# A change to a kernel

A Trainium2 kernel in Tile. Each change is traced through the code before it is run; then its result is given, and at the end why.

## The kernel

This version passes the check below. Parts that the changes do not touch are left out, as marked.

~~~python
from contextlib import ExitStack
from functools import partial
from itertools import chain
import concourse.bass as bass
import concourse.tile as tile
from concourse import mybir
from concourse._compat import with_exitstack
from concourse.hw_specs import get_activation_tables
from concourse.masks import make_identity
F32 = mybir.dt.float32
F32R = mybir.dt.float32r
AF = mybir.ActivationFunctionType
ALU = mybir.AluOpType
AX = mybir.AxisListType
PSUM = bass.MemoryType.PSUM
DRAM = bass.MemoryType.DRAM
@with_exitstack
def conv_preact_kernel(
    ctx: ExitStack,
    tc: tile.TileContext,
    x: bass.AP,
    conv_wt: bass.AP,
# ... lines 23 to 29 left out
):
    nc = tc.nc
    B, C, H, W = x.shape
    G = 8
    GC = C // G
    P = 128
    NH = H // P
    K = 5
    KK = K * K
    NL = C * KK
    PAD = K // 2
    HP = H + 2 * PAD
    NS = 8
    EPS = 1e-5
    SW = 32
    NST = W // SW
    SP = SW + 2 * PAD
    CI = 8
    CX = 128
    JG = 4
    LAG = 1
    RP = P + 2
    CT = (W + 2) * RP
    QC = 4
    QW = W // (P // QC)
    QG = 4
    RT = 2
    NT = P // (RT * C)
    RD = RT + 2
    RU = 16
    SA = 3
    XA = 5
    NU = H // RU
    LAG1 = 2
    const = ctx.enter_context(tc.tile_pool(name="const", bufs=1))
    dram = ctx.enter_context(tc.tile_pool(name="dram", bufs=1, space=DRAM))
    hs = [dram.tile([NST, HP, C, SP], F32, name=f"hs{b}") for b in range(B)]
    hst = [[dram.tile([C, CT], F32, name=f"hst{b}_{h}") for h in range(NH)] for b in range(B)]
    hsl = [[dram.tile([C, 2, CT], F32, name=f"hsl{b}_{h}") for h in range(NH)] for b in range(B)]
    CP = H * W + 1024
    x1s = [dram.tile([C, CP], F32, name=f"x1s{b}") for b in range(B)]
    sls = [dram.tile([C, CP], F32, name=f"sls{b}") for b in range(B)]
    ones = const.tile([P, P], F32, name="ones")
    nc.vector.memset(ones, 1.0 / P)
    mhalf = const.tile([P, G], F32, name="mhalf")
    nc.vector.memset(mhalf, -0.5)
    ub = const.tile([P, 1], F32, name="ub")
    ubrow = const.tile([1, C, NS], F32, name="ubrow")
    for s in range(NS):
        nc.vector.memset(ubrow[:, :, s : s + 1], 3.5 - s)
    ident = const.tile([P, P], F32, name="ident")
    make_identity(nc, ident)
    sel = const.tile([C, C, NS], F32, name="sel")
    nc.vector.tensor_copy(sel, ident[0:C, 0:C].unsqueeze(2).to_broadcast([C, C, NS]))
    onec = const.tile([P, 1], F32, name="onec")
    nc.vector.memset(onec, 1.0)
    flag = const.tile([1, 1], mybir.dt.int32, name="flag")
    gsel_sb = const.tile([P, G], F32, name="gsel_sb")
    nc.sync.dma_start(gsel_sb, gsel)
    bias_sb = const.tile([P, 1], F32, name="bias_sb")
    nc.sync.dma_start(bias_sb[0 : 6 * C], bias_w)
    nc.sync.dma_start(bias_sb[6 * C : P], bias_w[0 : P - 6 * C])
    wm = const.tile([P, K, C, K], F32, name="wm")
    KT = 6 * C + 1
    wn = const.tile([KT, K, C, K], F32R, name="wn")
    wt = const.tile([P, RD, 3, RT, C], F32, name="wt")
    nc.gpsimd.memset(wt, 0.0)
    ws = const.tile([RD * C, 3, RT, C], F32, name="ws")
    nc.gpsimd.memset(ws, 0.0)
    zrow = const.tile([C, W], F32, name="zrow")
    nc.gpsimd.memset(zrow, 0.0)
    edge = const.tile([P, 5], F32, name="edge")
    stat1 = ctx.enter_context(tc.tile_pool(name="stat1", bufs=1))
    st1 = [const.tile([P, G, NH * (W // CX), 6], F32, name=f"st1_{b}") for b in range(B)]
    def group_stats(pool, psum, st, name):
        mv = pool.tile([P, G, 2], F32, name=f"mv_{name}", tag="mv")
        for g in range(G):
            nc.vector.bn_aggr(mv[:, g, :], st[:, g].rearrange("p n s -> p (n s)"))
        mps = psum.tile([P, G], F32, name=f"mps_{name}", tag="qp")
        nc.tensor.matmul(mps, lhsT=ones, rhs=mv[:, :, 0], start=True, stop=True)
        mean = pool.tile([P, G], F32, name=f"mean_{name}", tag="mean")
        nc.vector.tensor_copy(mean, mps)
        d = pool.tile([P, G], F32, name=f"d_{name}", tag="d")
        nc.vector.tensor_sub(d, mv[:, :, 0], mean)
        nc.vector.tensor_mul(d, d, d)
        nc.vector.tensor_add(d, d, mv[:, :, 1])
        vps = psum.tile([P, G], F32, name=f"vps_{name}", tag="qp")
        nc.tensor.matmul(vps, lhsT=ones, rhs=d, start=True, stop=True)
        var = pool.tile([P, G], F32, name=f"var_{name}", tag="var")
        nc.vector.tensor_scalar(var, vps, EPS, None, ALU.add)
        rstd = pool.tile([P, G], F32, name=f"rstd_{name}", tag="rstd")
        nc.gpsimd.tensor_tensor(rstd, var, mhalf, ALU.pow)
        return mean, rstd
    def spline(f, t, r1, s2, s1):
        nc.scalar.activation(r1, t, AF.Relu, bias=1.0, scale=-1.0)
        nc.scalar.activation(s2, t, AF.Square, bias=2.0, scale=-1.0)
        nc.scalar.activation(s1, r1, AF.Square, scale=2.0)
        nc.vector.tensor_scalar(t, t, 2.0, 2.0, ALU.min, ALU.subtract)
        nc.vector.tensor_mul(s2, s2, t)
        nc.vector.tensor_mul(s1, s1, r1)
        nc.vector.tensor_add(f, s2, s1)
    def scales(b, psum):
        def small(n, name):
            return stat1.tile([P, n], F32, name=f"{name}_{b}", tag=name)
        mv = stat1.tile([P, G, 2], F32, name=f"mv_{b}", tag="mv")
        for g in range(G):
            nc.vector.bn_aggr(mv[:, g, :], st1[b][:, g].rearrange("p n s -> p (n s)"))
        yield
        ps = psum()[:, 0:G]
        nc.tensor.matmul(ps, lhsT=ones, rhs=mv[:, :, 0], start=True, stop=True)
        yield
        mean, d, rstd = small(G, "mean"), small(G, "d"), small(G, "rstd")
        q = stat1.tile([P, 6], F32, name=f"q_{b}", tag=f"q{b}")
        nc.vector.tensor_sub(d, mv[:, :, 0], ps)
        nc.vector.tensor_mul(mean, gsel_sb, ps)
        nc.vector.reduce_sum(q[:, 1:2], mean, AX.X)
        yield
        nc.scalar.activation(d, d, AF.Square)
        yield
        ps = psum()[:, 0:G]
        nc.tensor.matmul(ps, lhsT=ones, rhs=d, start=True, stop=False)
        nc.tensor.matmul(ps, lhsT=ones, rhs=mv[:, :, 1], start=False, stop=True)
        yield
        nc.vector.tensor_scalar(rstd, ps, EPS, None, ALU.add)
        yield
        nc.gpsimd.tensor_tensor(rstd, rstd, mhalf, ALU.pow)
        nc.gpsimd.tensor_mul(rstd, rstd, gsel_sb)
        yield
        nc.vector.reduce_sum(q[:, 0:1], rstd, AX.X)
        nc.vector.tensor_scalar(q[:, 1:2], q[:, 1:2], q[:, 0:1], -1.0, ALU.mult, ALU.mult)
        for k in range(2):
            nc.vector.tensor_scalar(q[:, 2 + k : 3 + k], q[:, k : k + 1], 2.5, None, ALU.mult)
        yield
        ps = psum()[:, 0:2]
        nc.tensor.matmul(
            ps, lhsT=sel.rearrange("p c s -> p (c s)"), rhs=q[0:C, 2:4], start=True, stop=True
        )
        yield
        nc.vector.tensor_copy(q[:, 4:5], ps[:, 0:1])
        nc.vector.tensor_add(q[:, 5:6], ps[:, 1:2], ub)
        sc[b] = tuple(q[:, k : k + 1] for k in (0, 1, 4, 5))
        yield
    sc = {}
    nrm = [const.tile([P, 2, G], F32, name=f"nrm{b}") for b in range(B)]
    NIM = 3
    def norm_tiles(prep):
        xps = [prep.tile([P, QC, W + 2 * PAD], F32, name=f"xp{h}", bufs=1) for h in range(NH)]
        tts, his, los = [
            [prep.tile([P, NH, QG, RP], d, name=f"{v}{n}", bufs=1) for n in range(2)]
            for v, d in (("tt", F32), ("hi", F32R), ("lo", F32R))
        ]
        for t in (*tts, *xps):
            nc.gpsimd.memset(t, 0.0)
        for t in (*his, *los):
            nc.gpsimd.memset(t.bitcast(F32), 0.0)
        return prep, xps, tts, his, los
    zero = const.tile([PAD * C, max(RP, NST * SP)], F32, name="zero")
    nc.vector.memset(zero, 0.0)
    zpad = const.tile([P, QC, PAD], F32, name="zpad")
    nc.vector.memset(zpad, 0.0)
    def normalize(b, ptr, tiles, held=None, copier=None):
        prep, xps, tts, his, los = tiles
        copier = copier or nc.scalar.copy
        for e in (0, HP - PAD):
            for r in range(PAD):
                nc.sync.dma_start(
                    hs[b][:, e + r].rearrange("s c w -> c s w"),
                    zero[0:C, 0 : NST * SP].rearrange("c (s w) -> c s w", s=NST),
                )
        for h in range(NH):
            for w in (0, (W + 1) * RP):
                nc.sync.dma_start(hst[b][h][:, w : w + RP], zero[0:C, 0:RP])
                nc.sync.dma_start(
                    hsl[b][h][:, :, w : w + RP].rearrange("c t r -> (c t) r"), zero[:, 0:RP]
                )
        moves = []
        def move():
            for f in [f for i, f in moves if i <= 0]:
                f()
            moves[:] = [(i - 1, f) for i, f in moves if i > 0]
        def load(q, h):
            if held is None and q < C // QC:
                nc.sync.dma_start(
                    xps[h][:, :, PAD : PAD + W],
                    x[b, q * QC : (q + 1) * QC, h * P : (h + 1) * P, :].rearrange(
                        "c p w -> p c w"),
                )
        def put_rows(q, h, hsp):
            r0 = PAD + h * P
            nc.sync.dma_start(
                hs[b][:, r0 : r0 + P, q * QC : (q + 1) * QC, :].rearrange(
                    "s r c w -> r s (c w)"),
                hsp.rearrange("p s c w -> p s (c w)"),
            )
        def put_columns(q, n):
            g0 = n * QG
            for h in range(NH):
                for to, ti, t in ((hst, 0, tts[n]), (hsl, 0, his[n]), (hsl, 1, los[n])):
                    d = to[b][h]
                    m = 2 if to is hsl else 1
                    t = t if t.dtype == F32 else t.bitcast(F32)
                    nc.sync.dma_start(
                        bass.AP(
                            tensor=d.tensor,
                            offset=d.offset + q * QC * m * CT + ti * CT + (1 + g0) * RP,
                            ap=[[QW * RP, W // QW], [m * CT, QC], [1, QG * RP]],
                        ),
                        t[:, h].rearrange("p g r -> p (g r)"),
                    )
        def border(t):
            nc.scalar.copy(t[:, 1, :, 0:1], t[:, 0, :, P : P + 1])
            nc.scalar.copy(t[:, 0, :, RP - 1 :], t[:, 1, :, 1:2])
        hts = {}
        def rows(q):
            for h in range(NH):
                xp = xps[h] if held is None else held[h][:, q * QC : (q + 1) * QC]
                hsp = prep.tile([P, NST, QC, SP], F32, name=f"hsp{b}_{q}_{h}", tag="hsp")
                ht = prep.tile([P, QW, W // QW, QC], F32, name=f"ht{b}_{q}_{h}", tag=f"ht{h}")
                hts[q, h] = ht
                for k in range(QC // GC):
                    g = q * (QC // GC) + k
                    kc = slice(k * GC, (k + 1) * GC)
                    how = dict(scale=nrm[b][:, 0, g : g + 1], bias=nrm[b][:, 1, g : g + 1])
                    nc.scalar.activation(
                        hsp[:, :, kc, :].rearrange("p s c w -> p c s w"),
                        bass.AP(
                            tensor=xp.tensor, offset=xp.offset + k * GC * (W + 2 * PAD),
                            ap=[xp.ap[0], [W + 2 * PAD, GC], [SW, NST], [1, SP]],
                        ),
                        AF.Identity, **how,
                    )
                    if k == QC // GC - 1:
                        nc.scalar.copy(hsp[:, 0, :, 0:PAD], zpad)
                        nc.scalar.copy(hsp[:, NST - 1, :, PAD + SW :], zpad)
                        moves.append((4, partial(put_rows, q, h, hsp)))
                    yield
                    nc.scalar.activation(
                        ht[:, :, :, kc].rearrange("p g w c -> p c w g"),
                        xp[:, kc, PAD : PAD + W].rearrange("p c (w g) -> p c w g", g=QW),
                        AF.Identity, **how,
                    )
                    if k == QC // GC - 1:
                        moves.append((4, partial(load, q + 1, h)))
                    yield
        def columns(q, n, h):
            tp = ptr.tile([P, QG, P], F32, name=f"tp{b}_{q}_{n}_{h}", tag="tp")
            def copy(t, to):
                to(t[:, h, :, 1 : 1 + P], tp)
                if h == 0:
                    to(t[:, 1, :, 0:1], tp[:, :, P - 1 :])
                else:
                    to(t[:, 0, :, RP - 1 :], tp[:, :, 0:1])
            for k in range(QG):
                nc.tensor.transpose(
                    tp[:, k, :], hts[q, h][:, n * QG + k].rearrange("p w c -> p (w c)"), ident
                )
            yield
# ... lines 287 to 289 left out
            nc.vector.tensor_sub(
                los[n][:, h, :, 1 : 1 + P], tp, his[n][:, h, :, 1 : 1 + P].bitcast(F32)
            )
            if h == NH - 1:
                moves.append((5, partial(border, los[n])))
                moves.append((9, partial(put_columns, q, n)))
            yield
            yield
# ... lines 298 to 302 left out
        for _ in rows(0):
# ... lines 304 to 320 left out
    with tc.tile_pool(name="prep0", bufs=2) as prep, tc.tile_pool(
        name="pre", bufs=1
    ) as pre, tc.tile_pool(
        name="xin", bufs=3
    ) as xin, tc.tile_pool(name="stat", bufs=2) as stat, tc.tile_pool(
        name="pstat", bufs=1, space=PSUM
    ) as pstat, tc.tile_pool(name="ptr0", bufs=3, space=PSUM) as ptr0:
        tiles = norm_tiles(prep)
        held = [pre.tile([P, C, W + 2 * PAD], F32, name=f"held{h}") for h in range(NH)]
        def load_x(n):
            b, h = divmod(n, NH)
            if b == 0:
                t = held[h][:, :, PAD : PAD + W]
                nc.gpsimd.memset(held[h][:, :, 0:PAD], 0.0)
                nc.gpsimd.memset(held[h][:, :, PAD + W :], 0.0)
            else:
                t = xin.tile([P, C, W], F32, name=f"xin_{n}", tag="xin")
            nc.sync.dma_start(t, x[b, :, h * P : (h + 1) * P, :].rearrange("c p w -> p c w"))
            return t
        loaded = [load_x(n) for n in range(5)]
        wr = pre.tile([P, NL], F32, name="wr")
# ... lines 342 to 346 left out
        wnr = pre.tile([KT, NL], F32, name="wnr")
# ... lines 348 to 357 left out
        sw = pre.tile([P, 3, 9, nm], F32, name="sw")
        ss = pre.tile([P, 3, 9, nm], F32, name="ss")
# ... lines 360 to 368 left out
        bw = pre.tile([nm, 9, nm], F32, name="bw")
        nc.sync.dma_start(bw, base_w)
        ups = pstat.tile([P, 1], F32, name="ups", tag="hps")
# ... lines 372 to 377 left out
        wps = pstat.tile([1, NL], F32, name="wps", tag="wps")
        def prepare0():
            def places(t):
                return t.rearrange("p (c m d) -> p m c d", c=C, m=K)
            wp = pre.tile([KT, K, C, K], F32, name="wp")
# ... lines 383 to 385 left out
            whi = pre.tile([KT, K, C, K], F32R, name="whi")
# ... lines 387 to 390 left out
            aw = pre.tile([P, 2, NL], F32, name="aw")
            nc.scalar.activation(aw[:, 0], wr, AF.Square)
            nc.scalar.activation(aw[0:KT, 1], wnr, AF.Square)
            times = pre.tile([KT, 1], F32, name="times")
# ... lines 395 to 399 left out
        def prepare1():
            nc.gpsimd.tensor_mul(sw, sw, ss)
            wc = pre.tile([P, 3, nm], F32, name="wc")
# ... lines 403 to 407 left out
            wb1 = pre.tile([nm, nm], F32, name="wb1")
# ... lines 409 to 416 left out
        hm = pre.tile([P, B * NH], F32, name="hm")
        xq = pre.tile([P, C, W], F32R, name="xq")
        idr = pre.tile([P, P], F32R, name="idr")
        nc.scalar.copy(idr, ident)
        ahead = iter(())
        for b in range(B):
            st = stat.tile([P, G, NH * (GC if b == 0 else 1), 6], F32, name=f"st0_{b}", tag=f"st0{min(b, 1)}")
            for hf in range(NH):
# ... lines 425 to 438 left out
                sq = pstat.tile([P, W], F32, name=f"sq_{n}", tag="sq")
# ... lines 440 to 450 left out
            ms = stat.tile([P, 2], F32, name=f"ms_{b}", tag="ms")
# ... lines 452 to 463 left out
            if b == 0:
                ahead = normalize(0, ptr0, tiles, held, nc.vector.tensor_copy)
                next(ahead)
        for _ in ahead:
            pass
        hm1 = pre.tile([P, 1], F32, name="hm1")
        nc.vector.tensor_reduce(hm1, hm, AX.X, ALU.max)
        hps = pstat.tile([1, P], F32, name="hps", tag="hps")
        nc.tensor.matmul(hps, lhsT=hm1, rhs=ident, start=True, stop=True)
        bd = pre.tile([1, 3], F32, name="bd")
        nc.vector.tensor_reduce(bd[:, 0:1], hps, AX.X, ALU.max)
        nc.vector.tensor_scalar(bd[:, 0:1], bd[:, 0:1], 9.0, 1.0, ALU.mult, ALU.add)
        nc.vector.tensor_reduce(bd[:, 1:2], wps, AX.X, ALU.max)
        nc.vector.tensor_mul(bd[:, 2:3], bd[:, 0:1], bd[:, 1:2])
        nc.vector.tensor_scalar(bd[:, 2:3], bd[:, 2:3], 40.0 * 40.0, None, ALU.is_lt)
        nc.vector.tensor_copy(flag, bd[:, 2:3])
    def in_order(first, last):
        for i in nc.cur_bb.bb.instructions[first:]:
            if isinstance(i, (mybir.BassTileRelease, mybir.BassTilePoolBoundary)):
                continue
            if i.engine in last:
                behind(i, last[i.engine])
            last[i.engine] = i.name
        return last
    def behind(i, name):
        tc.add_manual_dep(
            i, name,
            mybir.DependencyInfo(
                mybir.DependencyClass.NoSync, mybir.DependencyReason.DATA
            ),
            reason="order",
        )
    def newest(engine):
        return [i for i in nc.cur_bb.bb.instructions if i.engine == engine][-1]
    SPE, ACTE = mybir.EngineType.SP, mybir.EngineType.Activation
    def layer0(shift):
        arm = "g" if shift else ""
        marks = {}
        first = len(nc.cur_bb.bb.instructions)
        with tc.tile_pool(name=f"prep{arm}", bufs=2) as prep, tc.tile_pool(
            name=f"im{arm}", bufs=NIM
        ) as imp, tc.tile_pool(name=f"l0{arm}", bufs=2) as l0, tc.tile_pool(
            name=f"nd{arm}", bufs=3
        ) as ndp, tc.tile_pool(name=f"x1{arm}", bufs=3) as x1p, tc.tile_pool(name=f"ptr{arm}", bufs=1, space=PSUM) as ptr, tc.tile_pool(
            name=f"plog{arm}", bufs=3, space=PSUM
        ) as plog, tc.tile_pool(name=f"prc{arm}", bufs=1, space=PSUM) as prc:
            ans = [imp.tile([KT, CI * RP], F32R, name=f"an{n}{arm}", bufs=1) for n in range(NIM)]
# ... lines 511 to 516 left out
            strips = [(b, hf, s) for b in range(B) for hf in range(NH) for s in range(NST)]
            nci = SW // CI
            def load_im(n):
                b, hf, s = strips[n // nci]
                j0 = s * SW + n % nci * CI
                run = CI * RP - 2
                am = imp.tile([P, CI * RP], F32, name=f"am{n}{arm}", tag="am")
                d = hst[b][hf]
                for dj in range(3):
                    nd = 3 if dj < 2 else 2
                    nc.sync.dma_start(
                        am[dj * 3 * C : dj * 3 * C + nd * C, 0:run],
                        bass.AP(
# ... lines 530 to 535 left out
                for r in (0, 2 * C):
                    nc.sync.dma_start(
                        an.bitcast(F32)[r : r + 2 * C, 0:run],
                        bass.AP(
# ... lines 540 to 542 left out
                    )
                return am, an
            def load_u(n):
                b, hf, s = strips[n]
                u = l0.tile([P, K, C, SP], F32, name=f"u_{n}{arm}", tag="u")
                for m in range(K):
                    r0 = hf * P + m
                    nc.sync.dma_start(u[:, m], hs[b][s, r0 : r0 + P])
                return u
            def load_xc(n):
                b, hf, s = strips[n]
                xc = x1p.tile([P, C, CX], F32, name=f"xc_{n}{arm}", tag="xc")
                nc.sync.dma_start(
                    xc, x[b, :, hf * P : (hf + 1) * P, s * SW : s * SW + CX].rearrange(
                        "c p w -> p c w")
                )
                return xc
            waiting, later = [], []
            def after(k, f, *args):
                later.append([k, partial(f, *args)])
            def step():
                due = [f for k, f in later if k == 0]
                later[:] = [[k - 1, f] for k, f in later if k > 0]
                for f in due:
                    f()
            def sums():
                nd, j, e, done = waiting.pop(0)
                nc.vector.tensor_reduce(
                    nd[:, :, j : j + JG, :], e.rearrange("p t j m c d -> p t j c m d"),
                    AX.XY, ALU.add,
                )
                if done is not None:
                    done()
            def finish(n, nd, xc):
                after(LAG + 2, seed, n, nd, xc)
            def seed(n, nd, xc):
                r = prc.tile([P, SW, C], F32, name=f"r_{n}{arm}", tag="r")
                nc.scalar.activation(r, nd[:, 0], AF.Ln)
                nc.scalar.activation(r, r, AF.Exp, scale=-1.0)
                after(1, divide, n, nd, xc, r)
            def divide(n, nd, xc, r):
                nc.vector.tensor_mul(nd[:, 0], nd[:, 0], r)
                nc.vector.scalar_tensor_tensor(r, nd[:, 0], 2.0, r, ALU.subtract, ALU.mult)
                nc.vector.tensor_mul(nd[:, 1], nd[:, 1], r)
                after(LAG + 3, apply, n, nd, xc)
            def apply(n, nd, xc):
                w0 = strips[n][2] * SW % CX
                v = xc[:, :, w0 : w0 + SW]
                nc.gpsimd.tensor_sub(v, v, nd[:, 1].rearrange("p j c -> p c j"))
                if w0 + SW == CX:
                    after(2, statistics, n, xc)
            def statistics(n, xc):
                b, hf, s = strips[n]
                k = hf * (W // CX) + s * SW // CX
                for g in range(G):
                    nc.vector.bn_stats(
                        st1[b][:, g, k, :],
                        xc[:, g * GC : (g + 1) * GC, :].rearrange("p c w -> p (c w)"),
                    )
                after(2, store, n, xc)
            def store(n, xc):
                b, hf, s = strips[n]
                c0 = s * SW + SW - CX
                v = x1s[b][:, 0 : H * W].rearrange("c (p w) -> p c w", w=W)
                nc.scalar.dma_start(v[hf * P : (hf + 1) * P, :, c0 : c0 + CX], xc)
            nc.scalar.add_instruction(
# ... lines 609 to 616 left out
            us = [load_u(0)]
            ims.append(load_im(1))
            nxc, xc = load_xc(0), None
            ahead = iter(())
            for n, (b, hf, s) in enumerate(strips):
                if (hf, s) == (0, 0):
                    for _ in ahead:
                        pass
                    ahead = normalize(b + 1, ptr, tiles) if b + 1 < B else iter(())
                    if b == B - 1:
                        first_scales = scales(0, lambda: ptr.tile(
                            [P, QG, P], F32, name=f"ps0{arm}", tag="tp"
                        )[:, 0])
                last = (hf, s) == (NH - 1, NST - 1)
                if last:
                    for _ in ahead:
                        pass
                u = us.pop(0)
                if s * SW % CX == 0:
                    xc = nxc
                nd = ndp.tile([P, 2, SW, C], F32, name=f"nd_{n}{arm}", tag="nd")
                for j in range(0, SW, JG):
                    if j % CI == 0:
                        k = n * nci + j // CI
                        if k + 2 < len(strips) * nci:
                            ims.append(load_im(k + 2))
                        am, an = ims.pop(0)
                    if j == SW // 2:
                        if n + 1 < len(strips):
                            us.append(load_u(n + 1))
                        if s * SW % CX == 2 * SW and n + 2 < len(strips):
                            nxc = load_xc(n + 2)
                    e = l0.tile([P, 2, JG, K, C, K], F32, name=f"e_{n}_{j}{arm}", tag="e", bufs=LAG + 3)
                    for j1 in range(0, JG, 2):
                        lg = plog.tile([P, 2, 512], F32, name=f"lg_{n}_{j}_{j1}{arm}", tag="lg")
# ... lines 652 to 662 left out
                        if shift:
                            mx = l0.tile([P, 2, C], F32, name=f"mx_{n}_{j}_{j1}{arm}", tag="mx")
# ... lines 665 to 674 left out
                            nc.scalar.activation(ev, ev, AF.Exp)
                        else:
                            nc.scalar.activation(ev, lg[:, :, :NL], AF.Exp)
                    uv = bass.AP(
                        tensor=u.tensor, offset=u.offset + j,
                        ap=[u.ap[0], [1, JG], [SP, K * C], [1, K]],
                    )
                    nc.gpsimd.tensor_tensor(
                        e[:, 1].rearrange("p j m c d -> p j (m c) d"),
                        e[:, 0].rearrange("p j m c d -> p j (m c) d"), uv, ALU.mult,
                    )
                    done = partial(finish, n, nd, xc) if j + JG == SW else None
                    waiting.append((nd, j, e, done))
                    if len(waiting) > LAG:
                        sums()
                    step()
                    next(ahead, None)
                    if b == B - 1 and j == 0 and s > 0:
                        next(first_scales, None)
                if n == 0:
                    for t in sls:
                        for r in (0, H + 1):
                            nc.sync.dma_start(t[:, r * W : (r + 1) * W], zrow)
                if n == len(strips) - NST // 2:
                    marks[SPE] = newest(SPE).name
                if n == len(strips) - 2:
                    marks[ACTE] = newest(ACTE).name
            while waiting:
                sums()
            while later:
                step()
            return in_order(first, {}), marks
    def layer1(arm, last, marks):
        first = len(nc.cur_bb.bb.instructions)
        with ExitStack() as pools:
            def pool(name, bufs=1, **kw):
                return pools.enter_context(tc.tile_pool(name=f"{name}{arm}", bufs=bufs, **kw))
            def temps(name):
                p = pool(name)
                return [p.tile([P, RU // 2 + 1, W], F32, name=f"{name}{k}{arm}") for k in range(3)]
            def fixed(name, shape, n=1):
                p = pool(name)
                t = [p.tile(shape, F32, name=f"{name}{k}{arm}") for k in range(n)]
                return t
            XT, FT = [P, RU + 1, W], [P, RU + 2, W + 2]
            xt0, tmp0, xsp = fixed("xta", XT), temps("ta"), pool("xs", XA)
            f0, xrp = fixed("fa", FT), pool("xr", LAG1 + 2)
            tmp1, xt1, f1 = temps("tb"), fixed("xtb", XT), fixed("fb", FT)
            sl = fixed("sl", [RD * C, RU // RT, W + 2], 2)
            xtt, fb = xt0 + xt1 + fixed("xtc", XT), f0 + f1 + fixed("fc", FT)
            pad = fixed("pad", [P, W + 2])[0]
            pstat = pool("pstat1", space=PSUM)
            py = pool("py", 4, space=PSUM)
            units = [(b, u) for b in range(B) for u in range(NU)]
            def rows(t, dims, r):
                return bass.AP(tensor=t.tensor, offset=t.offset + r * W, ap=dims)
            def span(u):
                return 1 if u == 0 else 2, RU + 1 if u == NU - 1 else RU + 2
            def load_x(n):
                b, u = units[n]
                lo, hi = span(u)
                nc.sync.dma_start(
                    xtt[n % 3][:, 0 : hi - lo, :],
                    rows(x1s[b], [[CP, C], [0, NS], [1, (hi - lo) * W]], u * RU - 1 + lo),
                )
            def load_rows(n, p, name):
                b, u = units[n]
                t = p.tile([P, 2, W], F32, name=f"{name}_{n}{arm}", tag=name)
                for g in range(2):
                    nc.sync.dma_start(t[:, g], rows(x1s[b], [[W, 8], [CP, C], [1, W]], u * RU + 8 * g))
                return t
            def silu(n, t):
                b, u = units[n]
                nc.scalar.activation(t, t, AF.Silu, scale=sc[b][0], bias=sc[b][1])
            def put_silu(n, t):
                b, u = units[n]
                for g in range(2):
                    nc.sync.dma_start(
                        rows(sls[b], [[W, 8], [CP, C], [1, W]], 1 + u * RU + 8 * g), t[:, g]
                    )
            def load_silu(n):
                b, u = units[n]
                for d in range(RD):
                    nc.sync.dma_start(
                        sl[n % 2][d * C : (d + 1) * C, :, 1 : W + 1],
                        rows(sls[b], [[CP, C], [RT * W, RU // RT], [1, W]], u * RU + d),
                    )
            def features(n):
                b, u = units[n]
                lo, hi = span(u)
                mid = (lo + hi + 1) // 2
                for (a, z), tmp in (((lo, mid), tmp0), ((mid, hi), tmp1)):
                    xt = xtt[n % 3][:, a - lo : z - lo]
                    nc.scalar.activation(xt, xt, AF.Abs, scale=sc[b][2], bias=sc[b][3])
                    spline(fb[n % 3][:, a:z, 1 : W + 1], xt, *(t[:, 0 : z - a, :] for t in tmp))
            def halo(n):
                b, u = units[n]
                f = fb[n % 3]
                if u == 0:
                    nc.gpsimd.tensor_copy(f[:, 0, :], pad)
                else:
                    nc.sync.dma_start(f[:, 0:2, :], fb[(n - 1) % 3][:, RU : RU + 2, :])
                if u == NU - 1:
                    nc.gpsimd.tensor_copy(f[:, RU + 1, :], pad)
            waiting = []
            def put():
                b, u, yp, xr = waiting.pop(0)
                nc.vector.scalar_tensor_tensor(xr, yp, bias_sb, xr, ALU.add, ALU.add)
                for g in range(2):
                    nc.sync.dma_start(
                        rows(out[b], [[W, 8], [H * W, C], [1, W]], u * RU + 8 * g), xr[:, g]
                    )
            def outputs(n, xr):
                b, u = units[n]
                yp = py.tile([P, 2, W], F32, name=f"yp_{n}{arm}", tag="yp")
                M = RT * C
                for k, (d, e) in enumerate((d, e) for d in range(RD) for e in range(3)):
                    for t in range(NT):
                        nc.tensor.matmul(
                            yp[t * M : (t + 1) * M],
                            lhsT=wt[:, d, e].rearrange("p r o -> p (r o)"),
                            rhs=fb[n % 3][:, t * RT + d : t * RT + d + 9 : 8, e : e + W],
                            start=k == 0, stop=False,
                        )
                for e in range(3):
                    for t in range(NT):
                        nc.tensor.matmul(
                            yp[t * M : (t + 1) * M],
                            lhsT=ws[:, e].rearrange("p r o -> p (r o)"),
                            rhs=sl[n % 2][:, t : t + NT + 1 : NT, e : e + W],
                            start=False, stop=e == 2,
                        )
                waiting.append((b, u, yp, xr))
            more = chain(*(
                scales(b, lambda: pstat.tile([P, 8], F32, name=f"ps{arm}", tag="ps"))
                for b in range(1, B)
            ))
            load_x(0)
            ss = [load_rows(n, xsp, "xs") for n in range(XA)]
            load_x(1)
            nc.gpsimd.tensor_copy(pad, edge[:, 4:5].to_broadcast([P, W + 2]))
            for t in fb:
                for e in (0, W + 1):
                    nc.gpsimd.tensor_copy(
                        t[:, :, e : e + 1],
                        edge[:, 4:5].unsqueeze(2).to_broadcast([P, RU + 2, 1]),
                    )
            for t in sl:
                for e in (0, W + 1):
                    nc.gpsimd.memset(t[:, :, e : e + 1], 0.0)
            features(0)
            first_silu = len(nc.cur_bb.bb.instructions)
            for n in range(SA):
                t = ss.pop(0)
                silu(n, t)
                put_silu(n, t)
            load_silu(0)
            made = []
            for n in range(len(units)):
                if n > 0:
                    next(more, None)
                    features(n)
                if n + 2 < len(units):
                    load_x(n + 2)
                halo(n)
                for m, t in made:
                    put_silu(m, t)
                made = []
                if n + SA < len(units):
                    t = ss.pop(0)
                    silu(n + SA, t)
                    made.append((n + SA, t))
                if n + XA < len(units):
                    ss.append(load_rows(n + XA, xsp, "xs"))
                xr = load_rows(n, xrp, "xr")
                if len(waiting) >= LAG1:
                    put()
                if n + 1 < len(units):
                    load_silu(n + 1)
                outputs(n, xr)
            while waiting:
                put()
            order = {e: i for e, i in last.items() if e not in marks}
            in_order(first, order | marks)
            behind(
                next(i for i in nc.cur_bb.bb.instructions[first_silu:] if i.engine == ACTE),
                last[ACTE],
            )
# ... lines 863 to 870 left out
def kernel(x, L0_conv_conv_w, L0_conv_conv_b, L1_conv_base_weight, L1_conv_spline_weight,
# ... lines 872 to 875 left out
    C = 16
    def taps(w):
        w = np.asarray(w)
        w = w.reshape(C, C, 9, 3, 3, -1).transpose(3, 1, 2, 5, 4, 0)
        return w.reshape(3 * C, 9, -1, 3 * C)
    cw = np.asarray(L0_conv_conv_w)
    gsel = np.zeros((128, 8), np.float32)
    gsel[np.arange(128), np.arange(128) % C // 2] = 1.0
    ins = {
# ... lines 885 to 890 left out
        "bias_w": np.tile(np.asarray(L1_conv_bias_weight), 6).reshape(-1, 1),
# ... lines 892 to 895 left out
    for name, a in ins.items():
        a = np.ascontiguousarray(a)
        arrays[f"in_{name}_dram"] = a
        args.append(
            nc.dram_tensor(f"in_{name}_dram", a.shape, F32, kind="ExternalInput").ap()
        )
    args.append(nc.dram_tensor("out_0_dram", ins["x"].shape, F32, kind="ExternalOutput").ap())
    with tile.TileContext(nc) as tc:
        conv_preact_kernel(tc, *args)
    r = run_bass_kernel_spmd(nc, [arrays], core_ids=[0])
    return r.results[0]["out_0_dram"]
~~~

## The check

Each version is built for the chip and then run in the instruction-level simulator with its race detector on. The run must end, and the outputs must be finite and agree with the reference within bounds. A version can fail by a data race, a semaphore race, a deadlock, NaN or inf, wrong values, a read of memory that it has not written, or a refusal by the build. The simulator fills memory that was never written with NaN and refuses most reads of bytes that still belong to an earlier tile. Tile gives a tile its slot at its first write; tiles of one tag take their slots in the order in which the code first writes them, while other ready work may be reordered; a deadlock over slots is found when the kernel is built. The race detector takes semaphore waits and drains, with what follows from them, as order. Queue order serves between TensorE's matmuls and transposes, except in the row-tile case below; on another engine it does not order a compute instruction's write after an earlier compute instruction's read, whatever the distance. It also counts as data races, when nothing orders them, two engines on one PSUM bank and 32-partition quadrant, reads included; two matmuls from different row tiles of one tiling mode into one bank and quadrant; and two Pool instructions in which different Q7 cores both read or both write the same 16 partitions, the cores being counted from each operand's start partition. A wait on an engine's compute instruction covers its earlier compute instructions. Most reads of SBUF or PSUM bytes last written under another tensor's name are refused, padding included.

## Change 1, to the kernel above

~~~diff
--- before.py
+++ after.py
@@ -58,7 +58,7 @@
     RD = RT + 2
     RU = 16
     SA = 3
-    XA = 5
+    XA = 4
     NU = H // RU
     LAG1 = 2
     const = ctx.enter_context(tc.tile_pool(name="const", bufs=1))
@@ -130,8 +130,8 @@
         nc.vector.tensor_add(f, s2, s1)
     def scales(b, psum):
         def small(n, name):
-            return stat1.tile([P, n], F32, name=f"{name}_{b}", tag=name)
-        mv = stat1.tile([P, G, 2], F32, name=f"mv_{b}", tag="mv")
+            return stat1.tile([P, n], F32, name=f"{name}_{b}", tag=f"{name}{b % 2}")
+        mv = stat1.tile([P, G, 2], F32, name=f"mv_{b}", tag=f"mv{b % 2}")
         for g in range(G):
             nc.vector.bn_aggr(mv[:, g, :], st1[b][:, g].rearrange("p n s -> p (n s)"))
         yield
@@ -624,9 +624,8 @@
                         pass
                     ahead = normalize(b + 1, ptr, tiles) if b + 1 < B else iter(())
                     if b == B - 1:
-                        first_scales = scales(0, lambda: ptr.tile(
-                            [P, QG, P], F32, name=f"ps0{arm}", tag="tp"
-                        )[:, 0])
+                        bank = ptr.tile([P, QG, P], F32, name=f"ps{arm}", tag="tp")
+                        first_scales = [scales(k, partial(lambda k: bank[:, k], k)) for k in range(2)]
                 last = (hf, s) == (NH - 1, NST - 1)
                 if last:
                     for _ in ahead:
@@ -689,8 +688,8 @@
                         sums()
                     step()
                     next(ahead, None)
-                    if b == B - 1 and j == 0 and s > 0:
-                        next(first_scales, None)
+                    if b == B - 1 and j % (SW // 2) == 0 and s > 0:
+                        next(first_scales[j // (SW // 2)], None)
                 if n == 0:
                     for t in sls:
                         for r in (0, H + 1):
@@ -716,12 +715,12 @@
                 p = pool(name)
                 t = [p.tile(shape, F32, name=f"{name}{k}{arm}") for k in range(n)]
                 return t
-            XT, FT = [P, RU + 1, W], [P, RU + 2, W + 2]
-            xt0, tmp0, xsp = fixed("xta", XT), temps("ta"), pool("xs", XA)
-            f0, xrp = fixed("fa", FT), pool("xr", LAG1 + 2)
-            tmp1, xt1, f1 = temps("tb"), fixed("xtb", XT), fixed("fb", FT)
-            sl = fixed("sl", [RD * C, RU // RT, W + 2], 2)
-            xtt, fb = xt0 + xt1 + fixed("xtc", XT), f0 + f1 + fixed("fc", FT)
+            XT = [P, RU + 1, W]
+            xt0, tmp0 = fixed("xta", XT), temps("ta")
+            ssp, xrp = pool("ss", 2), pool("xr", XA + LAG1 + 2)
+            tmp1, xt1 = temps("tb"), fixed("xtb", XT)
+            ring = fixed("ring", [P, 3 * RU + 2, W + 2])[0]
+            sl, xtt = fixed("sl", [RD * C, RU // RT, W + 2], 2), xt0 + xt1 + fixed("xtc", XT)
             pad = fixed("pad", [P, W + 2])[0]
             pstat = pool("pstat1", space=PSUM)
             py = pool("py", 4, space=PSUM)
@@ -730,22 +729,32 @@
                 return bass.AP(tensor=t.tensor, offset=t.offset + r * W, ap=dims)
             def span(u):
                 return 1 if u == 0 else 2, RU + 1 if u == NU - 1 else RU + 2
-            def load_x(n):
+            def halves(u):
+                lo, hi = span(u)
+                mid = (lo + hi + 1) // 2
+                return lo, ((lo, mid), (mid, hi))
+            def place(n):
                 b, u = units[n]
-                lo, hi = span(u)
+                return (2 * (b % 2) + u) % 3 * RU
+            def load_x(n, half):
+                b, u = units[n]
+                lo, hs = halves(u)
+                a, z = hs[half]
                 nc.sync.dma_start(
-                    xtt[n % 3][:, 0 : hi - lo, :],
-                    rows(x1s[b], [[CP, C], [0, NS], [1, (hi - lo) * W]], u * RU - 1 + lo),
-                )
-            def load_rows(n, p, name):
+                    xtt[n % 3][:, a - lo : z - lo, :],
+                    rows(x1s[b], [[CP, C], [0, NS], [1, (z - a) * W]], u * RU - 1 + a),
+                )
+            def load_rows(n):
                 b, u = units[n]
-                t = p.tile([P, 2, W], F32, name=f"{name}_{n}{arm}", tag=name)
+                t = xrp.tile([P, 2, W], F32, name=f"xr_{n}{arm}", tag="xr")
                 for g in range(2):
                     nc.sync.dma_start(t[:, g], rows(x1s[b], [[W, 8], [CP, C], [1, W]], u * RU + 8 * g))
                 return t
             def silu(n, t):
                 b, u = units[n]
-                nc.scalar.activation(t, t, AF.Silu, scale=sc[b][0], bias=sc[b][1])
+                to = ssp.tile([P, 2, W], F32, name=f"ss_{n}{arm}", tag="ss")
+                nc.scalar.activation(to, t, AF.Silu, scale=sc[b][0], bias=sc[b][1])
+                return to
             def put_silu(n, t):
                 b, u = units[n]
                 for g in range(2):
@@ -759,41 +768,49 @@
                         sl[n % 2][d * C : (d + 1) * C, :, 1 : W + 1],
                         rows(sls[b], [[CP, C], [RT * W, RU // RT], [1, W]], u * RU + d),
                     )
-            def features(n):
+            def features(n, between):
                 b, u = units[n]
-                lo, hi = span(u)
-                mid = (lo + hi + 1) // 2
-                for (a, z), tmp in (((lo, mid), tmp0), ((mid, hi), tmp1)):
+                lo, hs = halves(u)
+                r0 = place(n)
+                for k, ((a, z), tmp) in enumerate(zip(hs, (tmp0, tmp1))):
+                    if k == 1:
+                        between()
                     xt = xtt[n % 3][:, a - lo : z - lo]
                     nc.scalar.activation(xt, xt, AF.Abs, scale=sc[b][2], bias=sc[b][3])
-                    spline(fb[n % 3][:, a:z, 1 : W + 1], xt, *(t[:, 0 : z - a, :] for t in tmp))
+                    spline(
+                        ring[:, r0 + a : r0 + z, 1 : W + 1], xt, *(t[:, 0 : z - a, :] for t in tmp)
+                    )
             def halo(n):
                 b, u = units[n]
-                f = fb[n % 3]
+                r0 = place(n)
                 if u == 0:
-                    nc.gpsimd.tensor_copy(f[:, 0, :], pad)
-                else:
-                    nc.sync.dma_start(f[:, 0:2, :], fb[(n - 1) % 3][:, RU : RU + 2, :])
+                    nc.gpsimd.tensor_copy(ring[:, r0, :], pad)
+                elif r0 == 0:
+                    nc.sync.dma_start(ring[:, 0:2, :], ring[:, 3 * RU : 3 * RU + 2, :])
                 if u == NU - 1:
-                    nc.gpsimd.tensor_copy(f[:, RU + 1, :], pad)
+                    nc.gpsimd.tensor_copy(ring[:, r0 + RU + 1, :], pad)
             waiting = []
-            def put():
-                b, u, yp, xr = waiting.pop(0)
-                nc.vector.scalar_tensor_tensor(xr, yp, bias_sb, xr, ALU.add, ALU.add)
-                for g in range(2):
-                    nc.sync.dma_start(
-                        rows(out[b], [[W, 8], [H * W, C], [1, W]], u * RU + 8 * g), xr[:, g]
-                    )
+            def put(lag=LAG1):
+                if len(waiting) >= lag:
+                    b, u, yp, xr = waiting[0]
+                    nc.vector.scalar_tensor_tensor(xr, yp, bias_sb, xr, ALU.add, ALU.add)
+            def store(lag=LAG1):
+                if len(waiting) >= lag:
+                    b, u, yp, xr = waiting.pop(0)
+                    for g in range(2):
+                        nc.sync.dma_start(
+                            rows(out[b], [[W, 8], [H * W, C], [1, W]], u * RU + 8 * g), xr[:, g]
+                        )
             def outputs(n, xr):
                 b, u = units[n]
                 yp = py.tile([P, 2, W], F32, name=f"yp_{n}{arm}", tag="yp")
-                M = RT * C
+                M, r0 = RT * C, place(n)
                 for k, (d, e) in enumerate((d, e) for d in range(RD) for e in range(3)):
                     for t in range(NT):
                         nc.tensor.matmul(
                             yp[t * M : (t + 1) * M],
                             lhsT=wt[:, d, e].rearrange("p r o -> p (r o)"),
-                            rhs=fb[n % 3][:, t * RT + d : t * RT + d + 9 : 8, e : e + W],
+                            rhs=ring[:, r0 + t * RT + d : r0 + t * RT + d + 9 : 8, e : e + W],
                             start=k == 0, stop=False,
                         )
                 for e in range(3):
@@ -807,53 +824,50 @@
                 waiting.append((b, u, yp, xr))
             more = chain(*(
                 scales(b, lambda: pstat.tile([P, 8], F32, name=f"ps{arm}", tag="ps"))
-                for b in range(1, B)
+                for b in range(2, B)
             ))
-            load_x(0)
-            ss = [load_rows(n, xsp, "xs") for n in range(XA)]
-            load_x(1)
+            for half in range(2):
+                load_x(0, half)
+            xr = [load_rows(n) for n in range(XA)]
+            for half in range(2):
+                load_x(1, half)
             nc.gpsimd.tensor_copy(pad, edge[:, 4:5].to_broadcast([P, W + 2]))
-            for t in fb:
-                for e in (0, W + 1):
-                    nc.gpsimd.tensor_copy(
-                        t[:, :, e : e + 1],
-                        edge[:, 4:5].unsqueeze(2).to_broadcast([P, RU + 2, 1]),
-                    )
+            for e in (0, W + 1):
+                nc.gpsimd.tensor_copy(
+                    ring[:, :, e : e + 1],
+                    edge[:, 4:5].unsqueeze(2).to_broadcast([P, 3 * RU + 2, 1]),
+                )
             for t in sl:
                 for e in (0, W + 1):
                     nc.gpsimd.memset(t[:, :, e : e + 1], 0.0)
-            features(0)
+            features(0, put)
             first_silu = len(nc.cur_bb.bb.instructions)
             for n in range(SA):
-                t = ss.pop(0)
-                silu(n, t)
-                put_silu(n, t)
-            load_silu(0)
+                put_silu(n, silu(n, xr[n]))
             made = []
             for n in range(len(units)):
+                if n % 2:
+                    next(more, None)
                 if n > 0:
-                    next(more, None)
-                    features(n)
-                if n + 2 < len(units):
-                    load_x(n + 2)
+                    features(n, put)
                 halo(n)
                 for m, t in made:
                     put_silu(m, t)
                 made = []
+                load_silu(n)
+                if n + 2 < len(units):
+                    load_x(n + 2, 0)
                 if n + SA < len(units):
-                    t = ss.pop(0)
-                    silu(n + SA, t)
-                    made.append((n + SA, t))
+                    made.append((n + SA, silu(n + SA, xr[n + SA])))
                 if n + XA < len(units):
-                    ss.append(load_rows(n + XA, xsp, "xs"))
-                xr = load_rows(n, xrp, "xr")
-                if len(waiting) >= LAG1:
-                    put()
-                if n + 1 < len(units):
-                    load_silu(n + 1)
-                outputs(n, xr)
-            while waiting:
-                put()
+                    xr.append(load_rows(n + XA))
+                if n + 2 < len(units):
+                    load_x(n + 2, 1)
+                store()
+                outputs(n, xr[n])
+            for _ in range(LAG1):
+                put(1)
+                store(1)
             order = {e: i for e, i in last.items() if e not in marks}
             in_order(first, order | marks)
             behind(
~~~

### Trace

1. Diff in order.
 - `XA` goes from 5 to 4.
 - `scales`: the `stat1` tags mv, mean, d and rstd gain a suffix `b % 2`.
 - layer0: one PSUM tile `bank` (tag "tp") replaces a tile per call; `first_scales` becomes a list for batches 0 and 1, stepped at j=0 and j=16.
 - layer1 pools: `xs` becomes `ss` (2 slots); `xr` has XA+LAG1+2 = 8 slots; three feature tiles become one `ring` of 50 rows.
 - `load_x` is split in halves; `place` picks a ring row; `load_rows` always uses "xr".
 - `silu` writes a new tile; `features` calls `put` between its halves; `halo` copies only when r0 is 0.
 - `put` is split into `put` and `store`; `outputs` reads the ring; `more` starts at batch 2 and steps on odd n; the main loop is reordered.

2. Sizes. `yp` [P,2,W] in a one-bank accumulation suggests W=256. `border` uses t[:,1] and t[:,0], so NH=2, H=256, NU=16, NST=8. `loaded = [load_x(n) for n in range(5)]` reaches b=2, so B is at least 3. The printed lines do not fix B further; the tags by `b % 2` and the `chain` over several batches suit B=4.

3. Are batch 0 and 1 statistics complete when read? A strip's last `e` is queued at step T. `sums` runs at T+1, `seed` at T+4, `divide` at T+6, `apply` at T+11 and `statistics` at T+14. In the last batch, s=1 j=0 is T+9 and j=16 is T+13, counted from the end of the batch before. With B=4 the last batch is 3, and batch 1 ended a whole batch earlier, so `bn_aggr` on st1[1] reads written entries. With B=3 the call at T+13 would precede the `bn_stats` at T+14 and read unwritten entries. That remains the one size-dependent doubt.

4. Do the generators finish? Each sets `sc[b]` before its tenth yield. In layer0, s=1..7 over two halves gives 14 calls per generator. In layer1, batch 2 takes n=1,3,..,19 and `silu(32)` is at n=29; batch 3 takes n=21..39 and `silu(48)` is at n=45. Both are early enough for B=4.

5. Can the two concurrent `scales` block each other on tags? Tags mv0/mv1, mean0/mean1 and so on are distinct, and `q` already had its own tag. Batch 2 reuses tag 0 after batch 0's reads end in layer0. No waiting cycle arises.

6. `bank`. Slot: `ptr` has bufs=1, but at b=B-1 the earlier `ahead` is drained and replaced by `iter(())`, so no later transpose wants "tp". Columns are 0:128 for batch 0 and 128:256 for batch 1, one PSUM bank. Could a start matmul of one generator break the other's sum? The Trainium skill says `first_mm` clears bits over the whole bank, not data. The only accumulating pair, `start=True, stop=False` then `start=False, stop=True`, lies between two yields, and `return in_order(first, {}), marks` chains each engine in traced order, so nothing of the other generator falls between. Completed data keeps its value until VectorE reads it. VectorE reads and TensorE writes in the bank belong to one tile, where bank-level dependencies order them.

7. `ring` by hand. Places in batch 0: u=0→row 0, 1→16, 2→32, 3→0, .., 15→0. Unit u=0 writes rows 1..17 and gets pad at row 0. u=1 writes 18..33 and finds its rows 16 and 17 already written by u=0. u=2 writes 34..49. u=3 writes 2..17, with `ring[:, 0:2, :], ring[:, 3 * RU : 3 * RU + 2, :]` supplying rows 0 and 1 from 48 and 49, which were u=2's last two. u=15 writes 2..16 and pad at 17.

8. Batch crossing. Batch 1 u=0 has place (2+0)%3=2: pad at 32, rows 33..49, no overlap with unit 15's rows 0..17. u=1 goes to row 0 and copies 48:50. u=15 has place 17%3=2, then batch 2 starts at row 0 with pad at 0. The top read row is 32+6+3+8=49, inside 50 rows. Stop is 50 too.

9. Who orders overwrites in the ring? Unit n's features reuse rows last read by earlier units (away from the batch crossings n-3 and n-2), whose `outputs` are traced before. Rows 16 and 17, for instance, are rewritten by u=3 after `outputs(1)`. These are accesses of one tile, so Tile emits the waits. The edge columns 0 and W+1 are written on all 50 rows at the start, under the name `ring`, so the first halo copy reads written bytes.

10. `xr` slots. Four loads come first, then xr[n+4] at iteration n needs the slot of n-4. `outputs(0)` and `outputs(1)` fill `waiting`; at n=2 `put` runs between the feature halves and `store` pops unit 0. So unit m is stored at m+2, and n-4 is stored at n-2. At n=63 unit 61 is stored, and the tail loop of two trips stores 62 and 63. `put` and `store` see the same condition in each iteration, since only `store` and `outputs` change the list.

11. `ss` slots. In the prologue the third `silu` waits for `put_silu(0)`, already traced. In the loop `put_silu(n+2)` precedes `silu(n+3)`. `load_silu(n)` reads sls rows u*16..u*16+17, needing units n-1, n and n+1; puts through n+2 are traced before it. `sl[n % 2]` was last read by `outputs(n-2)`.

12. `load_x` halves. For u=0, lo=1, hi=18, mid=10: parts of 9 and 8 rows, temps holding 9. Source offset is u*16-1+a and the destination starts at a-lo, matching the former single load. `xtt[(n+2) % 3]` was last read by `features(n-1)`.

13. In-order SP queue: halo, put_silu, load_silu, load_x, load_rows and store each wait only on work traced earlier. `put` on VectorE waits for `outputs(n-2)`. The tail of layer0 versus layer1 keeps the same `marks` edges, with silu(0) still the first ACT instruction after `first_silu`.

14. Space. Features fall from 55728 to 51600 bytes, and xs plus xr go from 18432 to 20480: layer1 shrinks by 2080 bytes. `stat1` grows slightly. PSUM in layer0 stays 1+6+1 banks. New operands keep their engines and memories.

15. Weighing. The riskiest new access is the two-generator use of `bank`, closed by the `in_order` chain and the one-tile bank dependencies. The remaining doubt is B=3, which would read statistics one step early. With B=4 nothing fails, so a pass is forecast.

Verdict before the run: it passes the check (chance of passing: 82 in 100).

### Result

The version passed the check.

## Why change 1 passed

A near version deadlocked:

~~~text
DeadlockException: Deadlock detected!
Tile mv_1_9992 (needed by I-9993, InstBNStatsAggregate from kernel.py::136) is waiting for a slot of tag 'mv' of pool 'stat1' (bufs=1); all of that tag's slots are held by mv_0_9901.
Tile e_50_0_10070 (needed by I-10076, InstActivation from kernel.py::676) is waiting for a slot of tag 'e' of pool 'l0' (bufs=4); all of that tag's slots are held by e_49_16_9977, e_49_20_10001, e_49_24_10033, e_49_28_10048.
Tile lg_50_4_2_10094 (needed by I-10095, InstMatmult from kernel.py::653) is waiting for a slot of tag 'lg' of pool 'plog' (bufs=3); all of that tag's slots are held by lg_50_0_0_10071, lg_50_0_2_10077, lg_50_4_0_10088.
[cut]
~~~

From that version to this one:

~~~diff
--- before.py
+++ after.py
@@ -131,6 +131,6 @@
     def scales(b, psum):
         def small(n, name):
-            return stat1.tile([P, n], F32, name=f"{name}_{b}", tag=name)
-        mv = stat1.tile([P, G, 2], F32, name=f"mv_{b}", tag="mv")
+            return stat1.tile([P, n], F32, name=f"{name}_{b}", tag=f"{name}{b % 2}")
+        mv = stat1.tile([P, G, 2], F32, name=f"mv_{b}", tag=f"mv{b % 2}")
         for g in range(G):
             nc.vector.bn_aggr(mv[:, g, :], st1[b][:, g].rearrange("p n s -> p (n s)"))
~~~

The most fragile place is the pair of interleaved generators. `first_scales = [scales(k, partial(lambda k: bank[:, k], k)) for k in range(2)]` steps batch 0 at j=0 and batch 1 at j=16 of one strip, so both have live `mv`, `d` and `rstd` tiles in `stat1`, whose pool has bufs=1.

The near version kept `tag="mv"` and `tag=name`. There, batch 0's `mv` is written at its first `next` and is still read later by `rhs=mv[:, :, 1]`, several steps on. Batch 1's first `bn_aggr` comes half a strip after batch 0's and needs the same single slot. The message names this: `mv_1` waits for the slot held by `mv_0`. The waits for `e` and `lg` are likely its consequence: VectorE instructions are chained by `in_order`, so `sums` stays behind the stuck `bn_aggr`, `e` slots are not released, and the exponentials and matmuls stop.

In this version the suffix `{b % 2}` gives the two batches separate slots. `q` already had its own tag per batch. Later batches in layer1 go through `chain`, one after another, so a batch reuses a slot whose earlier reader has finished. The rule that a tag shares `bufs` slots comes from the Tile description, and the message confirms it.

On a chip. No chip run of this version is shown, and a pass in the simulator leaves that open.

The trace in hindsight. The forecast was right. Step 5 decided it: "Tags mv0/mv1, mean0/mean1 and so on are distinct, and `q` already had its own tag" is exactly what separates this version from the deadlocked one. Step 6 rightly closed the shared bank by the `in_order` chain. Step 12 holds as printed: "parts of 9 and 8 rows" for u=0 is right for lo=1, hi=18, mid=10, and "Source offset is u*16-1+a" agrees with the code.

Step 3 left B=3 open; B and W were inferred. The pass settles that no unwritten statistics were read, for the B actually used.

To carry over. When two runs of a generator that were sequential become interleaved, check every tag they share in a pool with bufs=1: a tile of the first that is read again later blocks the second's first write.
